# A change to a kernel

A Trainium2 kernel in raw Bass. Each change is traced through the code before it is run; then its result is given, and at the end why.

## The inputs

The reference program's inputs, by name, type and shape:

~~~text
x: float32 [3125, 128]
src: int32 [103125]
dst: int32 [103125]
L0_gnn_Wl1: float32 [128, 128]
L0_gnn_bl1: float32 [128]
L0_gnn_Wr1: float32 [128, 128]
L0_gnn_Wl2: float32 [128, 128]
L0_gnn_bl2: float32 [128]
L0_gnn_Wr2: float32 [128, 128]
L1_gnn_W_self: float32 [128, 128]
L1_gnn_b_self: float32 [128]
L1_gnn_W_neigh: float32 [128, 128]
L1_gnn_b_neigh: float32 [128]
L2_gnn_W_neigh1: float32 [128, 128]
L2_gnn_W_self1: float32 [128, 128]
L2_gnn_b_self1: float32 [128]
L2_gnn_W_neigh2: float32 [128, 128]
L2_gnn_W_self2: float32 [128, 128]
L2_gnn_b_self2: float32 [128]
L2_gnn_W_neigh3: float32 [128, 128]
L2_gnn_W_self3: float32 [128, 128]
L2_gnn_b_self3: float32 [128]
L3_gnn_Wq: float32 [128, 128]
L3_gnn_bq: float32 [128]
L3_gnn_Wk: float32 [128, 128]
L3_gnn_bk: float32 [128]
L3_gnn_Wv: float32 [128, 128]
L3_gnn_bv: float32 [128]
L3_gnn_Wo: float32 [128, 128]
L3_gnn_bo: float32 [128]
L3_gnn_gamma1: float32 [128]
L3_gnn_beta1: float32 [128]
L3_gnn_gamma2: float32 [128]
L3_gnn_beta2: float32 [128]
~~~

## The kernel

This version passes the check below. Parts that the changes do not touch are left out, as marked.

~~~python
from contextlib import ExitStack
import concourse.bass as bass
from concourse import mybir
F32 = mybir.dt.float32
BF16 = mybir.dt.bfloat16
I32 = mybir.dt.int32
ALU = mybir.AluOpType
ACT = mybir.ActivationFunctionType
AX = mybir.AxisListType
ENG = mybir.EngineType
P = 128
N = 3125
E = 103125
D = 128
H = 8
DH = D // H
NT = -(-N // P)
NP = NT * P
NA = 3136
# ... lines 20 to 25 left out
GC = 4
GS = 6
GE = GC * GS * P
DT = 6
DN = DT * P
SKIP = 48
E0 = SKIP * GC * P
STACK_AT = NT - H
NG = -(-(E - E0) // GE)
NS = -(-E // (GC * P)) - SKIP
LASTBASE = N - P
LOWEST = 0.006737946999085467
QW = 42
QE = 8 * P
QN = GE // QE
# ... lines 41 to 46 left out
PEELED = 5
# ... lines 48 to 51 left out
PARTS = 3
YW = PARTS * D
# ... lines 54 to 56 left out
S_IN = (1, 2, 3, 4, 5, 6)
# ... lines 58 to 68 left out
class Num:
    def __init__(self, c, k=None, m=2):
        self.c, self.k, self.m = c, k, m
    def __add__(self, n):
        return Num(self.c + n, self.k, self.m)
    def __sub__(self, n):
        return self + -n
    def value(self, scale=1):
        return self.c * scale if self.k is None else self.k * (self.m * scale) + self.c * scale
    def slot(self, n=2):
        return self.c % n
    def count(self, engine, sem, held=None):
        if self.c > 0:
            engine.wait_ge(sem, self.value())
            if held is not None:
                engine.sem_inc(held, 1)
    def landed(self, engine, sems, held=None):
        if self.c >= 0:
            n = len(sems)
            turn = (self.c // n + 1) * 16
            engine.wait_ge(sems[self.slot(n)], turn if self.k is None else self.k * (self.m // n * 16) + turn)
            if held is not None:
                engine.sem_inc(held, 1)
class Chain:
    def __init__(self, engine, sem):
        self.engine, self.sem, self.steps, self.turned = engine, sem, 0, 0
# ... lines 95 to 102 left out
    def step(self, ins):
        self.start(ins)
        self.settle()
# ... lines 106 to 113 left out
def over_tiles(chain, step, lag, peeled=PEELED):
    for dt in range(peeled):
        before = chain.steps
# ... lines 117 to 123 left out
def over_tiles_ending(chain, step, lag, peeled=PEELED):
    for dt in range(peeled):
        before = chain.steps
# ... lines 127 to 133 left out
def peeled(p):
    return PEELED_LAST if p == 6 else PEELED
def exists(dt, lag):
    assert lag < PEELED
# ... lines 138 to 141 left out
def nth(passes, p, dt):
    return dt + NT * passes.index(p)
# ... lines 144 to 146 left out
def program(nc, t):
    with ExitStack() as ctx:
# ... lines 149 to 152 left out
        v.s = [dram(f"self_term{i}", (NP, D)) for i in range(2)]
        v.x = [dram(f"residual{i}", (NP, D)) for i in range(3)]
        v.h = dram("attention_input", (NP, D))
        v.kv = dram("keys_values", (NP, 2 * D))
        v.query_parts = dram("query_parts", (NP, YW), BF16)
        v.kt = dram("key_parts_turned", (NT * PARTS * P, P), BF16)
        v.qt = dram("query_parts_turned", (PARTS * P, DN), BF16)
        v.dense_counts = dram("dense_counts", (NP, DN), BF16)
        v.rel_rows = dram("group_rel_rows", (NC * P,), BF16)
        v.rel_cols = dram("group_rel_cols", (P, NC))
        v.ident = ctx.enter_context(nc.sbuf_tensor("ident", [P, P], F32))
        v.y_table = dram("y_table", (NP, YW), BF16)
        v.q_table = dram("q_table", (NP, D))
        v.totals = dram("totals", (NP, TW))
        v.odd = ctx.enter_context(nc.sbuf_tensor("odd_edges", [1, 1], I32))
        v.bases = ctx.enter_context(nc.sbuf_tensor("group_bases", [1, LEAD + NG + 4], I32))
        v.first_index = ctx.enter_context(nc.sbuf_tensor("first_index", [P, (GS - 1) * GC], I32))
        v.lane = ctx.enter_context(nc.sbuf_tensor("lane_f", [P, 1], F32))
# ... lines 171 to 176 stand in the diff
        with nc.If(odd < 1):
            dense_layers(nc, t, v, counts)
            attention(nc, t, v, counts)
        with nc.Else():
            dense_layers(nc, t, v, counts, by_edge=True)
            attention_by_edge(nc, t, v, counts)
class Room:
    def __init__(self, whole, start=0):
        self.whole, self.at = whole, start
    def take(self, name, shape, dt=F32):
        size = 1
        for n in shape[1:]:
            size *= n
        units = size * (1 if dt == BF16 else 2)
        piece = self.whole[0:shape[0], self.at:self.at + units]
        self.at += units + -units % 16
        assert self.at <= NT * NA + D, name
        piece = piece if dt == BF16 else piece.bitcast(dt)
        names = "abcd"[:len(shape) - 1]
        return piece.rearrange(f"p ({' '.join(names)}) -> p {' '.join(names)}", **dict(zip(names[1:], shape[2:])))
def phase(nc, stack, tag="", clear=False):
    handles = []
    def sb(name, shape, dt=F32):
        return stack.enter_context(nc.sbuf_tensor(name + tag, shape, dt))
    def ps(name, n):
        return [stack.enter_context(nc.psum_tensor(f"{name}{i}{tag}", [P, 512], F32)) for i in range(n)]
    def sem(name):
        if not clear:
            return stack.enter_context(nc.semaphore(name + tag))
        handles.append(nc.alloc_semaphore(name + tag))
        return handles[-1]
# ... lines 208 to 213 left out
def build_counts(nc, t, v, counts):
# ... lines 215 to 217 left out
    with ExitStack() as ctx:
        sb, ps, sem = phase(nc, ctx, "_build", clear=True)
# ... lines 220 to 246 left out
        words, ends = counts[:, :].bitcast(F32), (0, 3584, 10752, 30208, (NT * NA + D) // 2)
# ... lines 248 to 263 left out
        cols = counts[:, 0:NT * NA].rearrange("p (t n) -> p t n", n=NA)
# ... lines 265 to 275 left out
        held = sem("held")
        block = ctx.enter_context(nc.Block())
# ... lines 278 to 302 left out
        def _(pool):
# ... lines 304 to 334 left out
            def differences(g):
# ... lines 336 to 338 left out
                nc.gpsimd.tensor_tensor(square[:, g.slot(), :, :].rearrange("p (h c) n -> p h c n", h=2)[:, :, 0:BY_POOL, :],
                                        place.unsqueeze(1).unsqueeze(1).to_broadcast([P, 2, BY_POOL, P]),
                                        lows.unsqueeze(3).to_broadcast([P, 2, BY_POOL, P]), ALU.subtract).then_inc(diff_ready, 1)
# ... lines 342 to 350 left out
        def _(dve):
# ... lines 352 to 355 left out
            nc.vector.scalar_tensor_tensor(start_i[:, :], start_f[:, :], float(NA - WP), start_f[:, :], ALU.min, ALU.min).then_inc(start_ready, 1)
# ... lines 357 to 360 left out
            nc.vector.tensor_tensor(col_rel[:, :], dst_cols[:, :], col_base[:, :], ALU.subtract).then_inc(rel_ready, 1)
# ... lines 362 to 366 left out
            nc.vector.tensor_tensor(row_rel[:, :, :], dst_rows[:, :, :], row_base[:, :].unsqueeze(2).to_broadcast([P, CR, P]),
                                    ALU.subtract).then_inc(rel_ready, 1)
            chain.step(nc.vector.tensor_tensor(gap[:, :], v.bases[:, LEAD + 1:LEAD + NG + 1], v.bases[:, LEAD:LEAD + NG], ALU.subtract))
# ... lines 370 to 372 left out
            chain.step(nc.vector.tensor_scalar(gap_flag[:, 2:3], base_row[:, LEAD + NG + 4:LEAD + NG + 5], float(DN), None, ALU.is_ge))
# ... lines 374 to 383 left out
            for n in range(2):
                chain.step(nc.vector.tensor_tensor(pairs[0][:, :, n:n + 1], pairs[1][:, :, n:n + 1], pairs[2][:, :, 0:1], ALU.subtract))
# ... lines 386 to 411 left out
            def turn(k, last=False, flag=False):
                for j in range(UB // GB):
# ... lines 414 to 418 left out
                    _, first = nc.values_load_multi_w_load_instructions(
                        pair_starts[:, :, bass.ds(k * (UB // 2) + j * (GB // 2), GB // 2), 0], engines=(ENG.DVE,), min_val=0,
                        max_val=NA - WP, skip_runtime_bounds_check_because="bounded above by the min, below by the node numbers")
                    for i in range(GB):
# ... lines 423 to 425 left out
                        window = cols[:, :, bass.ds(first[i % 2 * (GB // 2) + i // 2], WP)]
# ... lines 427 to 464 left out
            def step(g):
                two_squares(g + 1)
                one_hot(g)
                other_squares(g + 1)
# ... lines 469 to 500 left out
def dense_layers(nc, t, v, counts, by_edge=False):
    RING = 4
    with ExitStack() as ctx:
        sb, ps, sem = phase(nc, ctx, "_by_edge" if by_edge else "", clear=by_edge)
        def sems(name, n=2):
            return [sem(f"{name}{i}") for i in range(n)]
# ... lines 507 to 515 left out
        kT = y3[0][:, 11:13, 0:2 * D].bitcast(F32)
        kT_part = y3[0][:, 13:15, 0:YW].rearrange("p a (k n) -> p a k n", k=PARTS)
        kT_rest = y3[0][:, 15, 0:2 * D].bitcast(F32)
# ... lines 519 to 540 left out
        w_in, w_q = sems("w_in"), sem("wq_in")
        s_ld, s_st, q_st, h_st = (sems(n) for n in ("s_ld", "s_st", "q_st", "h_st"))
        x_ld, x_st = (sems(n, RING) for n in ("x_ld", "x_st"))
        consts = sem("pass_consts")
        z_ready, z_read, out_ready, ss_ready, power_ready = (
            sem(n) for n in ("z_ready", "z_read", "out_ready", "ss_ready", "power_ready"))
# ... lines 547 to 549 left out
        h_ready, t_done, hT_ready, d_done, ys_ready, y_ready, s_ready = (
            sem(n) for n in ("h_ready", "t_done", "hT_ready", "d_done", "ys_ready", "y_ready", "s_ready"))
        bias_summed, part_ready, qkv_ready = sem("bias_summed"), sem("part_ready"), sem("qkv_ready")
# ... lines 553 to 559 stand in the diff
        dve_steps, act_steps, pool_steps, sp_steps = (sem(n) for n in ("p_dve", "p_act", "p_pool", "p_sp"))
        held = sem("held")
        WEIGHTS = [("L0_gnn_Wl1", "L0_gnn_Wr1"), ("L0_gnn_Wl2", "L0_gnn_Wr2"), ("L1_gnn_W_neigh", "L1_gnn_W_self"),
                   ("L2_gnn_W_neigh1", "L2_gnn_W_self1"), ("L2_gnn_W_neigh2", "L2_gnn_W_self2"),
                   ("L2_gnn_W_neigh3", "L2_gnn_W_self3"), ("L3_gnn_Wk", "L3_gnn_Wv")]
        BIASES = [("L0_gnn_bl1",), ("L0_gnn_bl2",), ("L1_gnn_b_self", "L1_gnn_b_neigh"), ("L2_gnn_b_self1",),
                  ("L2_gnn_b_self2",), ("L2_gnn_b_self3",), ("L3_gnn_bk", "L3_gnn_bv")]
        loads = [16 * (2 + len(b)) for b in BIASES]
# ... lines 568 to 573 stand in the diff
        def sync_passes(sp, passes):
            def load_weights(p):
                for n, name in enumerate(WEIGHTS[p]):
# ... lines 577 to 579 left out
            def load(p, dt):
                n = nth(ALL, p, dt)
                if p:
                    k = nth(S_IN, p, dt)
                    (k - 1).count(sp, out_ready, held)
                    nth(ALL, p - 1, dt).landed(sp, s_st, held)
                    sp.dma_start(s_in[:, k.slot(), :], rows(v.s[(p - 1) % 2], dt)).then_inc(s_ld[k.slot()], 16)
                if p in X_IN:
                    (n - (RING - 1)).count(sp, h_ready, held)
                    if p:
                        (nth(X_OUT, p, dt) - RING).landed(sp, x_st, held)
                    if p > 2:
                        nth(X_OUT, {3: 2, 6: 3}[p], dt).landed(sp, x_st, held)
                    k = nth(X_IN, p, dt)
                    sp.dma_start(x_in[:, k.slot(RING), :], rows(X_SRC[p], dt)).then_inc(x_ld[k.slot(RING)], 16)
                if p and by_edge:
                    k = nth(S_IN, p, dt)
                    (k - 1).count(sp, z_ready, held)
                    sp.dma_start(z_in[:, k.slot(), 0:D], rows(v.totals, dt)[:, 0:D]).then_inc(z_ld[k.slot()], 16)
                    sp.dma_start(z_in[:, k.slot(), YW:YW + H], rows(v.totals, dt)[:, D:TW]).then_inc(z_ld[k.slot()], 16)
            def load_next(p, dt):
                if dt.k is None and dt.c >= NT - 1:
                    if dt.c == NT - 1 and p < 6 and not by_edge:
# ... lines 603 to 605 left out
            def store_x(p, dt):
                if p in X_OUT:
                    k = nth(X_OUT, p, dt)
                    (k + 1).count(sp, x_ready, held)
                    sp.dma_start(rows(v.x[X_OUT.index(p)], dt), x_in[:, nth(X_IN, p, dt).slot(RING), :]).then_inc(x_st[k.slot(RING)], 16)
# ... lines 611 to 615 left out
            def store(p, dt):
# ... lines 617 to 620 left out
                else:
                    (dt + 1).count(sp, qkv_ready, held)
                    sp.dma_start(rows(v.kv, dt), qkv[:, dt.slot(), 0:2 * D]).then_inc(s_st[n.slot()], 16)
                    if by_edge:
                        sp.dma_start(rows(v.q_table, dt), qkv[:, dt.slot(), 2 * D:3 * D]).then_inc(q_st[dt.slot()], 16)
            def store_queries(p, dt):
                n = nth(ALL, p, dt)
                if p == 6 and not by_edge:
                    (n + 1).count(sp, y_ready, held)
                    sp.dma_start(rows(v.query_parts, dt), q_part[:, dt.slot(), :]).then_inc(q_st[dt.slot()], 16)
            def store_keys(p, dt):
                if p == 6 and not by_edge:
                    (dt + 1).count(sp, kT_split, held)
                    sp.dma_start(v.kt[bass.ds(dt.value(PARTS * P), PARTS * P), :].rearrange("(k p) n -> p k n", p=P),
                                 kT_part[:, dt.slot(), :, :]).then_inc(kT_st[dt.slot()], 16)
                    if dt.k is None and dt.c < DT:
# ... lines 637 to 648 stand in the diff
                sp.wait_ge(z_zeroed, passes[0] + 1)
            if 0 in passes:
                load(0, Num(0))
# ... lines 652 to 655 left out
            for p in passes:
                if p == 6:
                    sp.wait_ge(z_ready, NT * 5)
                    sp.dma_start(wq, t["L3_gnn_Wq"]).then_inc(w_q, 16)
                    sp.dma_start(bq, t["L3_gnn_bq"].partition_broadcast(P)).then_inc(w_q, 16)
                    if not by_edge:
# ... lines 662 to 665 left out
                if p == 4 and not by_edge:
                    sp.dma_start(v.dense_counts.rearrange("(t p) n -> p t n", p=P),
                                 counts[:, 0:NT * NA].rearrange("p (t n) -> p t n", n=NA)[:, :, 0:DN]).then_inc(dense_st, 16)
                if p == passes[0] and p:
                    load(p, Num(0))
                def step(dt):
                    first = dt.k is None and dt.c == 0
                    if not (p == 0 and dt.k is None and dt.c < 2):
                        load_next(p, dt)
                    if p and first:
                        sp.wait_ge(d_done, NT * p)
                        sp.wait_ge(s_ready, NT * p)
                        if p < 6:
                            load_weights(p + 1)
                    stage(lambda d: store_x(p, d), dt, LAG[p][0] + 1)
                    stage(lambda d: store_h(p, d), dt, LAG[p][1] + 1)
# ... lines 682 to 689 stand in the diff
            for sem_, n in ((s_st, nth(ALL, 6, Num(NT - 1))), (x_st, nth(X_OUT, 6, Num(NT - 1))), (h_st, Num(NT - 1)),
                            (q_st, Num(NT - 1))):
                for back in range(len(sem_)):
# ... lines 693 to 701 stand in the diff
            if 0 in passes:
                chain.step(nc.gpsimd.memset(y3[0][:, :, YW:YW + 2], 1.0))
# ... lines 704 to 707 left out
            if by_edge:
# ... lines 709 to 733 left out
            def self_term(p, dt):
# ... lines 735 to 737 left out
                (n + 1).count(pool, ys_ready)
                (n - 2).landed(pool, s_st)
# ... lines 740 to 746 stand in the diff
                    pool.sem_inc(held, 1)
                    chain.step(nc.gpsimd.tensor_scalar(parts[:, 1, :], kT_rest, 1.0, None, ALU.mult))
                    nc.gpsimd.tensor_tensor(parts[:, 2, :], kT_rest, parts[:, 1, :], ALU.subtract).then_inc(kT_split, 1)
                    (dt + 1).count(pool, kT_split)
                    if dt.k is None and dt.c < DT:
                        (dt + 1).count(pool, qT_part_ready)
                        parts = qT_part[:, dt.slot(), :, :]
                        nc.gpsimd.tensor_tensor(kT_rest, qT[:, dt.slot(), :], parts[:, 0, :], ALU.subtract).then_inc(qT_rest, 1)
                        pool.wait_ge(qT_rest, 2 * dt.c + 1)
                        nc.gpsimd.tensor_scalar(parts[:, 1, :], kT_rest, 1.0, None, ALU.mult).then_inc(qT_rest, 1)
                        pool.wait_ge(qT_rest, 2 * dt.c + 2)
                        nc.gpsimd.tensor_tensor(parts[:, 2, :], kT_rest, parts[:, 1, :], ALU.subtract).then_inc(qT_split, 1)
                        (dt + 1).count(pool, qT_split)
            for p in passes:
                if p:
                    weights_landed(pool, p)
                if p == 6 and not by_edge:
# ... lines 764 to 768 left out
                def step(dt):
                    new_x, norm, _, last = LAG[p]
                    if p < 6:
                        stage(lambda d: self_term(p, d), dt, last + 1)
                    stage(lambda d: h_norm(p, d), dt, norm)
                    stage(lambda d: deviation(p, d), dt, new_x)
                    stage(lambda d: sum_norm(p, d), dt, 0)
                    stage(lambda d: split_turned(p, d), dt, PEELED - 2)
                over_tiles(chain, step, PEELED - 2 if p == 6 else LAG[p][3] + 1, peeled(p))
        def tensor_passes(pe, passes):
            chain = pe_chain
            pe.wait_ge(consts, 1)
            def transpose(p, dt):
# ... lines 782 to 784 left out
                if p == 6 and not by_edge and dt.k is None and 2 <= dt.c < DT + 2:
                    (dt - 1).count(pe, qT_read)
                nc.tensor.transpose(t_bank[n.slot()][:, 0:P], h[:, n.slot(), :], v.ident[:, :]).then_inc(t_done, 1)
            def products(p, dt):
# ... lines 789 to 800 left out
                if p == 6:
                    ins = nc.tensor.matmul(out_[:, 2 * D:3 * D], hT[:, n.slot(), :], wq, start=True, stop=True)
                    if not by_edge:
# ... lines 804 to 807 left out
                        if dt.k is None and dt.c < DT:
# ... lines 809 to 811 left out
            def bank(p, dt):
                return z_bank[nth(S_IN, p, dt).slot(AHEAD)]
            def product(p, dt, source):
                width = YW + 1 if p == 1 else YW
                return nc.tensor.matmul(bank(p, dt)[:, 0:width], counts[:, bass.ds(dt.value(P) + source * NA, P)],
                                        y3[(p - 1) % 2][:, source, 0:width], start=source == 0, stop=source == NT - 1)
            def source_for_first_tiles(d):
                (d + 1).count(pe, y_ready)
                for n in range(AHEAD):
                    nc.tensor.matmul(z_bank[n][:, 0:YW + 1], counts[:, bass.ds(d.value(NA) + n * P, P)],
# ... lines 822 to 825 left out
            def begin(p, number):
                for i in range(begun_products[p], min(begun_products[p] + number, AHEAD * EARLY)):
                    source, n = (i, 0) if i < EARLY else divmod(i - EARLY, AHEAD - 1)
                    n += i >= EARLY
                    if source == 0:
                        (nth(S_IN, p, Num(n)) - (AHEAD - 1)).count(pe, z_read)
# ... lines 832 to 836 left out
            def finish_first_pass(first):
                for source in range(first, NT):
                    pe.wait_ge(y_ready, source + 1)
                    for n in range(AHEAD):
                        ins = product(1, Num(n), source)
                        if source == NT - 1:
                            ins.then_inc(z_ready, 1)
            def neighbour_sum(p, dt):
                k = nth(S_IN, p, dt)
                begun = dt.k is None and dt.c < AHEAD
                if by_edge:
# ... lines 848 to 851 left out
                    nc.tensor.matmul(bank(p, dt)[:, 0:width], v.ident[:, :], z_in[:, k.slot(), 0:width],
                                     start=True, stop=True).then_inc(z_ready, 1)
# ... lines 854 to 859 left out
                first = begun_sources[p][dt.c] if begun else 0
                if first == 0:
                    (k - (AHEAD - 1)).count(pe, z_read)
                for source in range(first, NT):
# ... lines 864 to 866 left out
                    if source == NT - 1:
                        ins.then_inc(z_ready, 1)
# ... lines 869 to 875 left out
                    if source == max(first, LATE_TURN if begun else 0, TURN_AT[p][0]):
                        stage(lambda d: transpose(p, d), dt, TURNED[p])
                    if source == (NT - 1 if begun else max(first + 4, TURN_AT[p][1])):
                        stage(lambda d: products(p, d), dt, TURNED[p])
            for p in passes:
                weights_landed(pe, p)
                def step(dt):
                    if p and (dt.k is not None or dt.c < NT):
                        neighbour_sum(p, dt)
                        return
                    filling = dt.k is None and NT <= dt.c and 0 < p < 6 and not by_edge
                    if filling and dt.c == NT:
                        begin(p + 1, FILL[p][0])
                    stage(lambda d: transpose(p, d), dt, TURNED[p])
                    if filling:
                        begin(p + 1, FILL[p][1])
                    stage(lambda d: products(p, d), dt, TURNED[p])
                    if filling:
                        begin(p + 1, FILL[p][2])
                    if p == 0 and not by_edge:
                        stage(source_for_first_tiles, dt, PEELED - 1)
                if p == 1 and not by_edge:
                    finish_first_pass(NT + TURNED[0] - PEELED + 1)
                over_tiles(chain, step, TURNED[p], peeled(p))
        def scalar_passes(act, passes):
            chain = act_chain
            act.wait_ge(consts, 1)
            if 0 in passes and not by_edge:
# ... lines 904 to 920 left out
            def query_part(p, dt):
                if p == 6:
                    (dt + 1).count(act, qkv_ready)
                    if by_edge:
                        nth(ALL, p, dt - 1).count(act, y_ready)
                    else:
                        (dt - 2).landed(act, q_st)
                    nc.scalar.activation(q_part[:, dt.slot(), 0:D], qkv[:, dt.slot(), 2 * D:3 * D], ACT.Copy,
                                         scale=float(DH) ** -0.5).then_inc(part_ready, 1)
            def turned_parts(p, dt):
                if p == 6 and not by_edge:
# ... lines 932 to 935 left out
                    (dt - 1).count(act, kT_split)
                    (dt - 2).landed(act, kT_st)
                    nc.scalar.activation(kT[:, dt.slot(), :], d_bank[n.slot()][:, 3 * D:4 * D], ACT.Identity,
                                         bias=bk_col).then_inc(kT_read, 1)
                    turn_query = dt.k is None and dt.c < DT
                    if turn_query:
                        (dt - 1).count(act, qT_split)
                        (dt - 2).landed(act, qT_st)
# ... lines 944 to 946 left out
                    nc.scalar.activation(kT_part[:, dt.slot(), 0, :], kT[:, dt.slot(), :], ACT.Copy).then_inc(kT_part_ready, 1)
# ... lines 948 to 950 left out
            def sum_squares(p, dt):
                n = nth(ALL, p, dt)
                if p in NORMED:
                    k = nth(S_IN, p, dt)
# ... lines 955 to 962 left out
            def next_h(p, dt):
                n = nth(ALL, p, dt)
                (n - 1).count(act, t_done)
                if p == 6:
                    (dt - 2).landed(act, h_st)
# ... lines 968 to 973 left out
                if p in (4, 5):
                    (nth(S_IN, p, dt) + 1).count(act, out_ready)
# ... lines 976 to 1001 left out
                def step(dt):
                    new_x, norm, log, last = LAG[p]
                    if p in (0, 1, 6):
                        stage(lambda d: turned(p, d), dt, TURNED[p])
                    stage(lambda d: log_map(p, d), dt, log)
                    if norm:
                        stage(lambda d: next_h(p, d), dt, norm)
                    stage(lambda d: tanh(p, d), dt, new_x)
                    if p not in (0, 1, 6):
                        stage(lambda d: turned(p, d), dt, TURNED[p])
                    stage(lambda d: second(p, d), dt, last)
                    stage(lambda d: sum_squares(p, d), dt, 0)
                    stage(lambda d: logs(p, d), dt, norm)
                    if p == 6:
                        stage(lambda d: query_part(p, d), dt, last + 2)
                        stage(lambda d: turned_parts(p, d), dt, last + 2)
                    if not norm:
                        stage(lambda d: next_h(p, d), dt, norm)
                over_tiles(chain, step, LAG[p][3] + 2 * (p == 6), peeled(p))
        def vector_passes(dve, passes):
# ... lines 1022 to 1024 left out
            def new_out(p, dt):
                n = nth(ALL, p, dt)
                this = out[:, n.slot(), :]
                if p:
                    k = nth(S_IN, p, dt)
                    z = z_bank[k.slot(AHEAD)]
                    k.count(dve, out_ready)
                    (k + 1).count(dve, z_ready)
# ... lines 1033 to 1039 left out
                    k.landed(dve, s_ld)
# ... lines 1041 to 1044 left out
            def new_x(p, dt):
# ... lines 1046 to 1051 left out
                if p:
# ... lines 1053 to 1060 left out
                    if p == 6:
                        (nth(S_IN, p, dt) + 1).count(dve, out_ready)
                    k.landed(dve, x_ld)
# ... lines 1064 to 1068 left out
                else:
                    k.landed(dve, x_ld)
# ... lines 1071 to 1086 left out
            def log_factor(p, dt):
                n = nth(ALL, p, dt)
                if p == 2:
                    (nth(SCALED, p, dt) + 1).count(dve, fn_ready)
                    chain.step(nc.vector.tensor_tensor(col(n, LOG1), col(n, LOG1), col(n, LOG2), ALU.subtract))
                    nc.vector.tensor_scalar(col(n, FAC), col(n, LOG1), 0.5, col(n, RMAX), ALU.mult, ALU.mult).then_inc(fac_ready, 1)
            def second(p, dt):
                n = nth(ALL, p, dt)
                nth(ALL, p, dt).count(dve, y_ready)
                if p < 6:
                    part = [y3[p % 2][:, bass.ds(dt.value(), 1), i * D:i * D + D].rearrange("p a d -> p (a d)") for i in range(PARTS)]
                    (n + 1).count(dve, ys_ready)
                    chain.step(nc.vector.tensor_tensor(rest[:, :], ys[:, n.slot(), 0:D], part[0], ALU.subtract))
                else:
                    part = [q_part[:, dt.slot(), i * D:i * D + D] for i in range(PARTS)]
                    (dt + 1).count(dve, part_ready)
                    chain.step(nc.vector.scalar_tensor_tensor(rest[:, :], qkv[:, dt.slot(), 2 * D:3 * D], float(DH) ** -0.5, part[0],
                                                              ALU.mult, ALU.subtract))
                chain.step(nc.vector.tensor_copy(part[1], rest[:, :]))
                nc.vector.tensor_tensor(part[2], rest[:, :], part[1], ALU.subtract).then_inc(y_ready, 1)
            def biased(p, dt):
                n = nth(ALL, p, dt)
                (n + 1).count(dve, d_done)
                (n - 2).landed(dve, s_st)
                if by_edge:
                    (dt - 2).landed(dve, q_st)
                chain.step(nc.vector.tensor_tensor(qkv[:, dt.slot(), 0:2 * D], d_bank[n.slot()][:, 0:2 * D], bias[p % 2][:, :], ALU.add))
                nc.vector.tensor_tensor(qkv[:, dt.slot(), 2 * D:3 * D], d_bank[n.slot()][:, 2 * D:3 * D], bq, ALU.add).then_inc(qkv_ready, 1)
            def input_step(dt):
                last = LAG[0][3] + 1
                if exists(dt, 0):
                    dt.landed(dve, x_ld)
                    seen = chain.start(nc.vector.bn_stats(stat[:, dt.slot(RING), BN], x_in[:, dt.slot(RING), :]))
                if exists(dt, last):
                    split = dt - last
                    parts = [y3[0][:, bass.ds(split.value(), 1), i * D:i * D + D].rearrange("p a d -> p (a d)") for i in range(PARTS)]
                    split.count(dve, y_ready)
                    (split + 1).count(dve, ys_ready)
                    left = chain.start(nc.vector.tensor_tensor(rest[:, :], ys[:, split.slot(), 0:D], parts[0], ALU.subtract))
# ... lines 1126 to 1129 left out
                if exists(dt, last):
                    chain.wait(left)
                    second_part = chain.start(nc.vector.tensor_copy(parts[1], rest[:, :]))
                stage(lambda d: norm_bias(0, d), dt, LAG[0][1])
# ... lines 1134 to 1139 stand in the diff
                    dve.wait_ge(w_q, 32)
                def step(dt):
                    if p == 0:
                        input_step(dt)
                        return
                    x, norm, log, last = LAG[p]
                    stage(lambda d: log_factor(p, d), dt, log)
                    if norm > x:
                        stage(lambda d: norm_bias(p, d), dt, norm)
                    if x:
                        stage(lambda d: new_x(p, d), dt, x)
                    stage(lambda d: new_out(p, d), dt, 0)
                    stage(lambda d: log_argument(p, d), dt, norm)
                    if not x:
                        stage(lambda d: new_x(p, d), dt, x)
# ... lines 1155 to 1160 stand in the diff
                block.sync(lambda sp: sync_passes(sp, passes))
                block.gpsimd(lambda pool: pool_passes(pool, passes))
# ... lines 1163 to 1165 left out
        if not by_edge:
            run(ALL)
            return
        for p in ALL:
            if p:
                sum_by_edge(nc, t, v, counts, z_bank[0], y3[(p - 1) % 2], f"_{p}")
            run((p,))
def attention(nc, t, v, counts):
    RG = GS
# ... lines 1175 to 1182 left out
    HC = DH + 1
    HS, ALONE = P + HC, H - 1
    WIDE_TILES, SIDE = GC, DN - GC * P
    LAST_AT = GS * NG + 1
    BATCH = DT // 2
    GATHER_PART, SUMS_AT = PARTS * DH, GS * (NT + 1) - 4
    PR = 6
    WIDE = GC * P
    BN, MV, LOG, RSTD = slice(0, 6), slice(6, 8), 8, 9
    TILES_AT = SUMS_AT + 2
    with ExitStack() as ctx:
        room = Room(counts)
        holes = [Room(counts, (STACK_AT + n) * NA + DN) for n in range(H)]
        sb, ps, sem = phase(nc, ctx)
        rows_kv = room.take("rows_kv", [P, RG, GC, 2 * D])
        rel_wide = room.take("rel_wide", [P, 2, GE], BF16)
        node_of_edge = room.take("spread", [P, 2, GE], BF16)
        pick = room.take("pick", [P, MR, GC, P])
# ... lines 1201 to 1209 left out
        key_stack = holes[0].take("key_stack", [P, 2, H, P], BF16)
        query_stack = v.query_stack
# ... lines 1212 to 1214 left out
        tile_counts = room.take("tile_counts", [P, 2, DN], BF16)
        weighted = [holes[1 + n // 2].take("weighted", [P, WIDE]) for n in range(PR)]
        room_below = holes[4].take("room_below", [P, 2, WIDE])
        head_sums = [holes[5].take("head_sums", [P, WIDE]) for n in range(2)]
        tile_total = room.take("tile_total", [P, DT, TW])
        n2T_all = room.take("n2T_all", [P, BATCH, D])
        h_all, x_all, h1_all, h2_all = (
            [query_stack[:, 2 * n + b, :].bitcast(F32).rearrange("p (t d) -> p t d", d=D) for b in range(2)] for n in range(4))
        assert room.at <= STACK_AT * NA
# ... lines 1224 to 1226 left out
        index = sb("a_index", [P, RG, GC], I32)
# ... lines 1228 to 1233 left out
        stat, tile_stat = sb("a_stat", [P, 2, 12]), sb("a_tile_stat", [P, DT, 12])
# ... lines 1235 to 1262 left out
        held = sem("a_held")
# ... lines 1264 to 1268 left out
        block = ctx.enter_context(nc.Block())
# ... lines 1270 to 1300 left out
        def over_steps(step, chain=None, per_turn=0):
# ... lines 1302 to 1314 left out
        def _(sp):
            sp.dma_start(first_wide[:, :], t["group_first"][0:LEAD + NG + 4].partition_broadcast(P)).then_inc(first_ld, 16)
            def bases(pair, k=None):
# ... lines 1318 to 1321 left out
                first = pair * 2 * QN + QN if k is None else k * (2 * QN) + (pair * 2 * QN + QN)
                _, query_regs = nc.values_load_multi_w_load_instructions(
                    v.query_bases[0:1, bass.ds(first, 2 * QN)], engines=(ENG.SP,), min_val=0, max_val=QLAST,
# ... lines 1325 to 1339 left out
            def load_tile(g):
# ... lines 1341 to 1344 left out
                for first in range(0, P, GATHER_PART):
                    last = min(first + GATHER_PART, P)
                    sp.dma_start(key_stack[first:last, n, :, :].rearrange("p h n -> p (h n)"),
                                 rows_now[0:last - first, :]).then_inc(tile_ld[n], 16)
# ... lines 1349 to 1376 left out
            load_wide(Num(0))
            _, first_bases = nc.values_load_multi_w_load_instructions(
                v.query_bases[0:1, 0:QN], engines=(ENG.SP,), min_val=0, max_val=QLAST,
# ... lines 1380 to 1385 stand in the diff
            turn(Num(0), regs, 0)
            sp.dma_start(wo[:, :], t["L3_gnn_Wo"]).then_inc(w_ld, 16)
            sp.dma_start(bo[:, :], t["L3_gnn_bo"].rearrange("(a n) -> a n", a=1)).then_inc(w_ld, 16)
# ... lines 1389 to 1402 left out
            for b in range(2):
                first = b * BATCH * P
                sp.dma_start(h_all[b], v.h[first:first + BATCH * P, :].rearrange("(t p) d -> p t d", p=P)).then_inc(tiles_ld, 16)
                sp.dma_start(x_all[b], v.x[2][first:first + BATCH * P, :].rearrange("(t p) d -> p t d", p=P)).then_inc(tiles_ld, 16)
# ... lines 1407 to 1419 left out
        def _(pool):
            def step(s, g, j):
                if sub(s):
                    (s - (RG - 2)).count(pool, index_ready, held)
                    (s - (RG - 1)).count(pool, msg_done, held)
                    (s - (LEAD_OF_GATHERS - 1)).count(pool, prod_done, held)
                    preloaded = s.k is None and s.c < RG - 1
                    for c in range(GC):
                        column = v.first_index[:, s.c * GC + c:s.c * GC + c + 1] if preloaded else index[:, j, c:c + 1]
                        nc.gpsimd.indirect_dma_start(rows_kv[:, j, c, :], None, v.kv,
                                                     bass.IndirectOffsetOnAxis(column, 0)).then_inc(gathered[j], 16)
                    if s.k is None and s.c == 0:
                        nc.gpsimd.iota(iota[:, :].bitcast(I32), [[1, P]], base=0, channel_multiplier=0).then_inc(iota_ready, 1)
                        pool.wait_ge(iota_ready, 1)
                        nc.gpsimd.tensor_copy(iota[:, :], iota[:, :].bitcast(I32)).then_inc(iota_ready, 1)
# ... lines 1435 to 1439 left out
        def _(act):
            chain = Chain(act, act_steps)
            nc.scalar.preload_act_table_set("natural_log_exp_and_others")
            def stage_index(s, j):
                nc.scalar.activation(index[:, j, :], src_cols[:, bass.ds((s + SKIP).value(GC), GC)], ACT.Copy).then_inc(index_ready, 1)
            act.wait_ge(consts, 6)
            def square(s, g, j):
                if j == 0:
                    g.landed(act, wide_ld)
# ... lines 1449 to 1477 left out
            def step(s, g, j):
# ... lines 1479 to 1508 left out
                if s.k is None and s.c == SUMS_AT + 1:
                    act.wait_ge(sums_turned, 1)
                    for i in range(DT):
# ... lines 1512 to 1514 left out
                        first = i // 2 * HC
                        alone = tile_bank(DT + i % 2)[:, first:first + HC]
# ... lines 1517 to 1554 left out
        def _(pe):
# ... lines 1556 to 1595 left out
            def lay_counts(g, side):
                if not tile(g):
                    return
                if side:
                    unit(g, H).count(pe, weighed)
                    ins = nc.tensor.matmul(counts_bank[:, 0:SIDE], ident_b, tile_counts[:, g.slot(), WIDE:DN], start=True, stop=True)
# ... lines 1602 to 1885 left out
def add_by_edge(nc, t, v, sb, stack, tag, bank, table=None):
    attend = table is None
    _, _, sem = phase(nc, stack, f"_ge{tag}", clear=True)
# ... lines 1889 to 1895 left out
    index = sb("index", [P, 2], I32)
# ... lines 1897 to 1899 left out
    same, before = sb("same", [P, P], dt), sb("before", [P, P])
    dup, count = sb("dup", [P, 1]), sb("count", [P, 1])
# ... lines 1902 to 1905 left out
    cols_in, consts, low_ready, zeroed, tables_ready, landed, row_in, staged = (sem(n) for n in ("cols_in", "consts", "low_ready", "zeroed", "tables_ready", "landed", "row_in", "staged"))
    got, clip_ready, exp_ready, msg_ready = (sem(n) for n in ("got", "clip", "exp", "msg"))
    summed, new_ready, dve_steps, pool_steps, held = (sem(n) for n in ("summed", "new", "dve", "pool", "held"))
# ... lines 1909 to 1913 left out
    def chunk_before(engine, k):
        if not isinstance(k, int):
            engine.wait_ge(landed, k * 16)
    with nc.Block() as block:
        @block.sync
        def _(sp):
# ... lines 1920 to 1932 left out
            sp.wait_ge(landed, NCE * 16)
        @block.gpsimd
        def _(pool):
# ... lines 1936 to 1942 left out
            def chunk(k):
                pool.wait_ge(staged, k + 1)
                pool.sem_inc(held, 1)
                nc.gpsimd.indirect_dma_start(rows_in[:, :], None, v.kv if attend else v.y_table,
                                             bass.IndirectOffsetOnAxis(index[:, 0:1], 0)).then_inc(got, 16)
                nc.gpsimd.indirect_dma_start(old[:, :], None, v.totals, bass.IndirectOffsetOnAxis(index[:, 1:2], 0)).then_inc(got, 16)
                if attend:
                    nc.gpsimd.indirect_dma_start(q_rows[:, :], None, v.q_table,
                                                 bass.IndirectOffsetOnAxis(index[:, 1:2], 0)).then_inc(got, 16)
                pool.wait_ge(new_ready, k + 1)
                pool.sem_inc(held, 1)
                nc.gpsimd.indirect_dma_start(v.totals, bass.IndirectOffsetOnAxis(target[:, :], 0), new[:, :], None,
                                             bounds_check=NP - 1, oob_is_err=False).then_inc(landed, 16)
            over_chunks(pool, chunk)
        @block.scalar
        def _(act):
            act.wait_ge(cols_in, 32)
            act.wait_ge(low_ready, 1)
            def chunk(k):
                chunk_before(act, k)
                nc.scalar.activation(index[:, 0:1], src_cols[:, bass.ds(k, 1)], ACT.Copy).then_inc(held, 1)
                nc.scalar.activation(index[:, 1:2], low_cols[:, bass.ds(k, 1)], ACT.Copy).then_inc(staged, 1)
# ... lines 1965 to 2059 left out
def finish(nc, t, v, sums, tag=""):
    with ExitStack() as ctx:
        sb, ps, sem = phase(nc, ctx, tag)
        RING = 4
        FIRST, SECOND, LAST = 1, 2, 4
        def sems(name):
            return [sem(f"{name}{i}") for i in range(RING)]
# ... lines 2067 to 2083 left out
        h_ld, x_ld, st = sems("f_h_ld"), sems("f_x_ld"), sems("f_st")
# ... lines 2085 to 2089 left out
        held = sem("f_held")
# ... lines 2091 to 2105 left out
            def step(dt):
                stage(load_h, dt, 0)
                stage(load_x, dt, 1)
                stage(store, dt, LAST)
# ... lines 2110 to 2138 left out
            def step(dt):
                stage(deviation(0), dt, FIRST)
                stage(scale, dt, SECOND + 1)
                stage(result, dt, LAST)
                stage(deviation(1), dt, SECOND)
# ... lines 2144 to 2162 left out
            def step(dt):
                stage(transpose_values, dt, 0)
                stage(transpose_normed, dt, SECOND + 1)
                stage(product, dt, SECOND + 1)
# ... lines 2167 to 2177 left out
            def step(dt):
                stage(relu, dt, LAST)
                stage(copy, dt, SECOND + 1)
            over_tiles(Chain(act, act_steps), step, LAST)
        @block.vector
        def _(dve):
            chain = Chain(dve, dve_steps)
            dve.wait_ge(w_in, 16 * 6)
            def step(dt):
                values, first, second, third, last = (dt - lag for lag in range(5))
# ... lines 2188 to 2286 left out
~~~

## The check

Each version is built for the chip and then run in the instruction-level simulator with its race detector on. The run must end, and the outputs must be finite and agree with the reference within bounds. A version can fail by a data race, a semaphore race, a deadlock, NaN or inf, wrong values, a read of memory that it has not written, or a refusal by the build. The simulator fills memory that was never written with NaN and refuses most reads of bytes that still belong to an earlier tile.

## Change 1, to the kernel above

~~~diff
--- before.py
+++ after.py
@@ -171,6 +171,7 @@
         v.query_bases = ctx.enter_context(nc.sbuf_tensor("query_bases", [1, QN * (NG + 3)], I32))
         counts = ctx.enter_context(nc.sbuf_tensor("counts", [P, NT * NA + D], BF16))
         v.query_stack = counts[:, STACK_AT * NA:NT * NA].rearrange("p (h n) -> p h n", n=NA)[:, :, 0:DN]
+        v.kT_st = [ctx.enter_context(nc.semaphore(f"keys_turned_st{i}")) for i in range(2)]
         build_counts(nc, t, v, counts)
         odd = nc.values_load(v.odd[0:1, 0:1], min_val=0, max_val=1,
                              skip_runtime_bounds_check_because="a maximum of comparisons")
@@ -553,7 +554,8 @@
         w_turned, bq_ready, dense_st = sem("w_turned"), sem("bq_scaled"), sem("dense_counts_st")
         kT_read, kT_part_ready, kT_split, qT_read, qT_part_ready, qT_split = (
             sem(n) for n in ("kT_read", "kT_part", "kT_split", "qT_read", "qT_part", "qT_split"))
-        kT_st, qT_st, qT_rest, stack_ld = sems("kT_st"), sems("qT_st"), sem("qT_rest"), sem("stack_ld")
+        kT_st = v.kT_st
+        qT_st, qT_rest, stack_ld = sems("qT_st"), sem("qT_rest"), sem("stack_ld")
         query_rows_turned = v.qt.rearrange("(r h) n -> r h n", h=H)
         z_ld, z_zeroed = (sems("z_ld"), sem("z_zeroed")) if by_edge else (None, None)
         z_in = counts[:, 0:4 * (YW + H)].bitcast(F32).rearrange("p (a n) -> p a n", a=2)
@@ -568,6 +570,7 @@
         def weights_landed(engine, p):
             engine.wait_ge(w_in[p % 2], sum(loads[p % 2:p + 1:2]))
         X_SRC = {0: t["x"], 2: t["x"], 3: v.x[0], 6: v.x[1]}
+        SPLIT_BY_DVE = 3
         sp_chain, pool_chain, pe_chain, act_chain, dve_chain = (
             Chain(e, m) for e, m in ((nc.sync, sp_steps), (nc.gpsimd, pool_steps), (nc.tensor, sp_steps),
                                      (nc.scalar, act_steps), (nc.vector, dve_steps)))
@@ -637,12 +640,14 @@
                         (dt + 1).count(sp, qT_split, held)
                         sp.dma_start(v.qt[:, dt.c * P:dt.c * P + P].rearrange("(k p) n -> p k n", p=P),
                                      qT_part[:, dt.slot(), :, :]).then_inc(qT_st[dt.slot()], 16)
-            def load_stack():
-                sp.wait_ge(dense_st, 16)
-                (nth(S_IN, 6, Num(DT - 1)) + 1).count(sp, z_ready)
-                for d in range(DT - 2, DT):
-                    Num(d).landed(sp, qT_st)
-                for b in range(H):
+            STACK_STEPS = (DT + PEELED - 2, DT + PEELED - 1, DT + PEELED, NT - 2)
+            def load_stack(first):
+                if first == 0:
+                    sp.wait_ge(dense_st, 16)
+                    (nth(S_IN, 6, Num(DT - 1)) + 1).count(sp, z_ready)
+                    for d in range(DT - 2, DT):
+                        Num(d).landed(sp, qT_st)
+                for b in range(first, first + 2):
                     part = b // PARTS
                     sp.dma_start(v.query_stack[b * DH:b * DH + DH, :, :], query_rows_turned[part * DH:part * DH + DH, :, :]).then_inc(stack_ld, 16)
             if by_edge:
@@ -682,8 +687,8 @@
                     stage(lambda d: store(p, d), dt, min(LAG[p][3] + 2, PEELED - 1))
                     stage(lambda d: store_queries(p, d), dt, PEELED - 1)
                     stage(lambda d: store_keys(p, d), dt, PEELED - 1)
-                    if p == 6 and not by_edge and dt.k is None and dt.c == DT + PEELED:
-                        load_stack()
+                    if p == 6 and not by_edge and dt.k is None and dt.c in STACK_STEPS:
+                        load_stack(2 * STACK_STEPS.index(dt.c))
                 over_tiles_ending(sp_chain, step, PEELED - 1 if p == 6 else min(LAG[p][3] + 2, PEELED - 1), peeled(p))
             if 6 not in passes:
                 return
@@ -693,9 +698,6 @@
                     (n - back).landed(sp, sem_, held)
             if by_edge:
                 return
-            for sem_, n in ((kT_st, Num(NT - 1)), (qT_st, Num(DT - 1))):
-                for back in range(len(sem_)):
-                    (n - back).landed(sp, sem_, held)
             sp.wait_ge(stack_ld, 16 * H)
         def pool_passes(pool, passes):
             chain = pool_chain
@@ -740,7 +742,7 @@
                 nc.gpsimd.tensor_tensor(s_out[:, n.slot(), 0:D], ys[:, n.slot(), D:2 * D], bias[p % 2][:, 0:D],
                                         ALU.add).then_inc(s_ready, 1)
             def split_turned(p, dt):
-                if p == 6 and not by_edge:
+                if p == 6 and not by_edge and (dt.k is not None or dt.c < NT - SPLIT_BY_DVE):
                     (dt + 1).count(pool, kT_part_ready)
                     parts = kT_part[:, dt.slot(), :, :]
                     chain.step(nc.gpsimd.tensor_tensor(kT_rest, kT[:, dt.slot(), :], parts[:, 0, :], ALU.subtract))
@@ -1134,6 +1136,14 @@
                 if exists(dt, last):
                     chain.wait(second_part)
                     nc.vector.tensor_tensor(parts[2], rest[:, :], parts[1], ALU.subtract).then_inc(y_ready, 1)
+            def split_turned(d):
+                dve.wait_ge(kT_split, d)
+                dve.wait_ge(kT_part_ready, d + 1)
+                parts = kT_part[:, d % 2, :, :]
+                chain.step(nc.vector.tensor_tensor(kT_rest, kT[:, d % 2, :], parts[:, 0, :], ALU.subtract))
+                chain.step(nc.vector.tensor_copy(parts[:, 1, :], kT_rest))
+                nc.vector.tensor_tensor(parts[:, 2, :], kT_rest, parts[:, 1, :], ALU.subtract).then_inc(kT_split, 1)
+                dve.wait_ge(kT_split, d + 1)
             for p in passes:
                 if p == 6:
                     weights_landed(dve, p)
@@ -1155,6 +1165,8 @@
                     stage(lambda d: second(p, d), dt, last + 1 + 2 * (p == 6))
                     if p == 6:
                         stage(lambda d: biased(p, d), dt, last + 1)
+                    if p == 6 and not by_edge and dt.k is None and dt.c - 4 >= NT - SPLIT_BY_DVE:
+                        split_turned(dt.c - 4)
                 over_tiles(chain, step, LAG[p][3] + 1 + 2 * (p == 6), peeled(p))
         def run(passes):
             with nc.Block() as block:
@@ -1380,6 +1392,8 @@
                 skip_runtime_bounds_check_because="bounded above by the min, below by the node numbers")
             load_queries(Num(0), first_bases)
             sp.dma_start(rel_cols[:, SKIP * GC:NC], v.rel_cols[:, SKIP * GC:NC]).then_inc(cols_ld, 16)
+            for back in range(2):
+                Num(NT - 1 - back).landed(sp, v.kT_st)
             load_tile(Num(0))
             sp.dma_start(src_cols[:, SKIP * GC:NC], t["src_cols"][:, SKIP * GC:NC]).then_inc(src_ld, 16)
             regs = bases(0)
~~~

### Trace

1. Hunks in order.
 - `program`: two semaphores `v.kT_st`, held for the whole program.
 - `dense_layers`: `kT_st = v.kT_st` replaces `sems("kT_st")`, and `SPLIT_BY_DVE = 3` is added.
 - `load_stack`: eight loads split into four calls of two, at steps (9, 10, 11, 23).
 - End of `sync_passes`: final waits on `kT_st` and `qT_st` removed.
 - Pool `split_turned`: skips concrete tiles 22 and up.
 - DVE: new `split_turned(d)` on `kT_rest`, `kT_part`, `kT_split`, called at `dt.c - 4`.
 - `attention`, SP: waits on `v.kT_st` before `load_tile(Num(0))`.

2. Sizes: NT = ceil(3125/128) = 25, DT = 6, PEELED = 5, DN = 768, STACK_AT = 17. `PEELED_LAST` and the loop helpers' bodies are left out. The passing code required a concrete `dt.c == DT + PEELED` = 11, so steps 9 and 10 of pass 6 are concrete too.

3. Does step 23 reach `load_stack(6)`? It needs `dt.k is None` there. The SP uses `over_tiles_ending`, and `load_next` tests `dt.k is None and dt.c >= NT - 1`, so 24 is concrete in that helper. `Num` moves in pairs (`m=2`), and slots by `c % 2` fit a peeled end of 23 and 24. Then calls 0, 2, 4 and 6 issue eight DMAs: `stack_ld` = 8·16 = 128, what `sp.wait_ge(stack_ld, 16 * H)` wants. The printed lines support this; the helper's body is left out.

4. Can step 9 load too early? `store_keys` has lag 4, so at dt = 9 it issues tile 5's `v.qt` store just before `load_stack(0)`. The waits are `Num(4).landed` (slot 0, 48) and `Num(5).landed` (slot 1, 48): three stores of 16 each per slot. All six query stores have landed, and the Trainium skill's DMA page makes the full increment the proof of landing. Later pairs follow those waits in SP program order.

5. Does the stack overwrite counts still in use? `v.query_stack` is columns 0..767 of node tiles 17..24. The PE reads columns `dt*128` of each source, so tiles 0..5 are the readers. `(nth(S_IN, 6, Num(5)) + 1).count(sp, z_ready)` covers their last products, and `dense_st` covers the DRAM copy. Moving from step 11 to 9 keeps both waits. Tiles 6 and later read columns from 768 up, disjoint from the stack.

6. Who splits each key tile? Pool's lag is 3. With rolled dt ending at 24 its rolled tiles end at 21, and the concrete tail dt = 25, 26, 27 gives 22, 23, 24, all skipped. DVE takes them at dt = 26, 27, 28. Its tail length is `LAG[6][3] + 3`; the value of `LAG` is left out. `exists` asserts lag < 5, so `LAG[6][3]` is at most 1. ACT's `last + 2` lines up with Pool's 3 when it is 1, giving a DVE tail through 28.

7. Is the handover on `kT_split` safe? DVE waits `kT_split >= 22` for tile 22, so Pool's last increment and its reads of `kT_rest` precede DVE's first write. Tile 23 waits 23 and tile 24 waits 24, both DVE increments. The two producers never increment unordered. ACT's `(dt - 1).count(act, kT_split)` wants 21, 22, 23; SP wants 23, 24, 25. The final count is 25.

8. Is any new DVE operand stale or overwritten? `kT_part_ready >= d + 1` follows ACT's write of part 0. ACT waited `(dt - 2).landed(act, kT_st)` first, so slot 0 was stored from tile 20 before tile 22 overwrites it. `chain.step` settles each of the first two DVE instructions before the next, which answers the skill's VectorE warning that DRAIN does not secure a read after a write. `kT_rest` is fp32 [128, 128], the output bf16, all in SBUF starting at partition 0: legal, with equal quadrants.

9. Does DVE block something that feeds it? With last = 1:
 - dt = 26: `second(22)`, `biased(24)`, then split 22, which needs ACT's dt = 25 `turned_parts(22)`. ACT there needs `qkv_ready` 23 from DVE dt = 24 and older stores.
 - dt = 27: split 23 needs ACT dt = 26, which needs `kT_split` 22 and `kT_st` of tile 21.
 - dt = 28: `second(24)` needs `part_ready` 25 from ACT dt = 27, where `query_part` stands before `turned_parts`; ACT's wait for `kT_split` 23 was met at DVE dt = 26.

 No cycle appears.

10. Are the attention counts right? `Num(24).landed`: slot 0, (12+1)·16 = 208, thirteen even tiles. `Num(23).landed`: slot 1, 12·16 = 192, twelve odd tiles. The semaphores sit outside `phase`, so neither its clearing nor its scope touches them. `load_tile(Num(0))`, where the key stack is gathered, follows the waits. The by-edge branch makes no use of these semaphores.

11. What else did the removed waits protect? `qT_st` was already fully waited in `load_stack(0)`. The `kT_st` wait also kept `kT_part` = `y3[0][:, 13:15, ...]` alive until the last stores had read it. Now the dense scope can close with tile 24 still being read by DMA. Do attention's tensors land on those bytes and get written before the SP wait? `y3`'s allocation and most of attention's `sb` list are left out. `kT_part` begins after thirteen rows of at least 768 bytes, so at least 9984 bytes into `y3[0]`. The printed attention buffers of size (`rows_kv`, `rel_wide`, `pick`, stacks) come from `Room(counts)`, not fresh SBUF, and the printed fresh tensors (`a_index`, `a_stat`, `a_tile_stat`) are small. An overlap is not shown, yet no printed wait by Pool or DVE would exclude it.

12. Weighing. The split handover, the counts and the stack schedule all close. The riskiest access is the last `kT_part` store outliving its buffer, a possible data race resting on unseen addresses. For the DRAM keys, the line that closes the hazard is `Num(NT - 1 - back).landed(sp, v.kT_st)`. The forecast is a pass, with a data race as the main alternative.

Verdict before the run: it passes the check (chance of passing: 62 in 100).

### Result

The version failed with a data race.

~~~text
RaceCondition: Single-core race (core 0)
WRITE(counts) without proper synchronization with prior op READ(counts) which is PE instruction #4957, but this WRITE is only synchronized with PE instructions through #4936. The current op is SDMA packets on HWDGE queue of SP (qSPDynamicHW) engines 0,1,2,3,4,5,6,7,8,9,10,11,12,13,14,15 (#615 on engine 0).
Prior Instruction I-10127 :  PE Matmult out=[dt.float32@z_bank1_set:[[512, 128], [1, 384]]] in=[dt.bfloat16@y_parts1_set+6144:[[9600, 128], [1, 384]], dt.bfloat16@counts_set:R[PE_tmp_10125][[78528, 128], [1, 128]]] start_tensor_calc=False stop_tensor_calc=False tile_size=(128, 128) tile_position=(0, 0) 
Current Instruction I-3108 :  SP DMACopy out=[dt.bfloat16@counts_set+7592000:[[78528, 16], [3136, 8], [1, 768]]] in=[dt.bfloat16@query_parts_turned_set+196608:[[768, 128], [1, 1], [1, 768]]] queue=qSPDynamicHW mode=Copy oob_is_err=True cce_op=AluOpType.bypass single_packet=False ant_dge_precooked=False  update:S[stack_ld]+=16
~~~

## Trying a fix

The write is `load_stack(6)`: 7592000 = 96 * 78528 + 17 * 3136, so b = 6, node tile 17; `STACK_STEPS` issues it at step `NT - 2` = 23. The prior read, PE #4957, takes `y_parts1` at 6144 = 16 * 384, source 16. Step 5 calls tiles from 6 up disjoint, but tile 24 reads columns 3072 to 3199 while `NA` is 3136: 64 columns fall in the next source's block, here 17, under the stack. SP is ordered only through PE #4936. At steps 9 to 11 the loads are likely ordered before tile 24 by later landings; `NT - 2` puts the last pair beside it. That pair must follow tile 24's last product. Step `NT + 1` with a `z_ready` wait supplies this, since moving it earlier would crowd the spread loads.

~~~diff
--- before.py
+++ after.py
@@ -641,5 +641,5 @@
                         sp.dma_start(v.qt[:, dt.c * P:dt.c * P + P].rearrange("(k p) n -> p k n", p=P),
                                      qT_part[:, dt.slot(), :, :]).then_inc(qT_st[dt.slot()], 16)
-            STACK_STEPS = (DT + PEELED - 2, DT + PEELED - 1, DT + PEELED, NT - 2)
+            STACK_STEPS = (DT + PEELED - 2, DT + PEELED - 1, DT + PEELED, NT + 1)
             def load_stack(first):
                 if first == 0:
@@ -648,4 +648,6 @@
                     for d in range(DT - 2, DT):
                         Num(d).landed(sp, qT_st)
+                if first == 6:
+                    (nth(S_IN, 6, Num(NT - 1)) + 1).count(sp, z_ready)
                 for b in range(first, first + 2):
                     part = b // PARTS
~~~

The wait is for 150 `z_ready` increments, the last one on source 24 of tile 24, so every overrunning read precedes the last two loads. Step 26 is likely concrete in SP's tail, and its store of tile 23 likely already follows tile 24's product, so a deadlock is unlikely. `stack_ld` still reaches 128. The main remaining risk is a race on `kT_part`, which the last store may read after the dense scope closes. A pass is favoured. Chance of passing: 70 in 100.

The patched version passed the check.

The run confirms that step 26 is reached and that the last pair, held for tile 24's product, no longer races; the patched version was not run on a chip. The patch cures the fault. Whether the explicit wait adds to the step's own order was not tested alone and rests on left-out lags. Following tile 24 is one choice and not a must: loads ordered before its overrunning reads, as in the version before the change, passed too. It gives up the overlap of that pair with tile 24. The early end of `kT_part` remains a place to check.

## Why change 1 failed

The deciding rule is a column spill: in `counts[:, bass.ds(dt.value(P) + source * NA, P)]` the padded last tile runs past its source's pitch. Before the change all eight loads were issued at step 11. Later `s_ld` increments likely ordered them before that tile's reads, since the Trainium skill's DMA page says a semaphore write lands after that engine's earlier writes.

On a chip the mixed bytes reach only output rows 3136..3199, above N = 3125, so likely only the checker objects (not run).

The trace in hindsight. Step 5 went wrong: "Tiles 6 and later read columns from 768 up, disjoint from the stack." It assumed that a tile's 128 columns stay inside its source's pitch, and the last tile's end, 24·128 + 128 = 3200, was not computed. The extra `+ D` in `counts`, sized `NT * NA + D`, shows room for a read past the last source.

Step 5 also tested only the move from step 11 to 9. Step 3 had established the last pair's step, but no step set it against the PE's position. Step 3's reason that `Num` moves in pairs does not fit these loops: with the four `x_st` semaphores `self.m // n * 16` would be 0 for `m=2`, so a rolled turn must be a multiple of four tiles. Its conclusion holds, since the message's write with b = 6 shows that step 23 is concrete.

Step 12's "the stack schedule all close" therefore fails. The race it kept as an alternative, step 11's early end of `kT_part`, is another place. The patched version retains that removal and the simulator reported nothing there, which does not settle the chip.

To carry over. When loads into a region of a shared buffer are delayed in a tile loop, compute the last tile's column range in numbers against the row pitch, since a padded last tile can read into the next row's start, and compare it with the new issue step.
